# A change to a kernel

A Trainium2 kernel in raw Bass. Each change is traced through the code before it is run; then its result is given, and at the end why.

## The inputs

From the reference program:

~~~python
kernel_name = 'mk_adaln_ffn_d2_seqx_r4_a8d453'
~~~

The reference program's inputs, by name, type and shape:

~~~text
x: float32 [16, 256, 256]
cond_1024: float32 [16, 256]
L0_cond_router_W: float32 [512, 8]
L0_cond_router_bias: float32 [8]
L0_cond_w1: float32 [256, 512]
L0_cond_w3: float32 [256, 512]
L0_cond_w2: float32 [512, 256]
L0_cond_W1e: float32 [8, 256, 256]
L0_cond_W2e: float32 [8, 256, 256]
L0_ffn_gamma: float32 [256]
L0_ffn_beta: float32 [256]
L0_ffn_w_q: float32 [2048, 256]
L0_ffn_keys: float32 [8, 64, 2, 128]
L0_ffn_key_in: float32 [4096, 256]
L0_ffn_key_out: float32 [4096, 256]
L1_cond_Wx: float32 [256, 1024]
L1_cond_Wh: float32 [256, 1024]
L1_cond_b: float32 [1024]
L1_ffn_ln1_g: float32 [256]
L1_ffn_ln1_b: float32 [256]
L1_ffn_w_qkv: float32 [256, 768]
L1_ffn_b_qkv: float32 [768]
L1_ffn_w_o: float32 [256, 256]
L1_ffn_b_o: float32 [256]
L1_ffn_ln2_g: float32 [256]
L1_ffn_ln2_b: float32 [256]
L1_ffn_gate_w: float32 [256, 8]
L1_ffn_gate_b: float32 [8]
L1_ffn_W1: float32 [8, 256, 1024]
L1_ffn_b1: float32 [8, 1024]
L1_ffn_W2: float32 [8, 1024, 256]
L1_ffn_b2: float32 [8, 256]
~~~

## The kernel

This version passes the check below. Parts that the changes do not touch are left out, as marked.

~~~python
import concourse.bass as bass
from concourse import mybir
from contextlib import ExitStack
NB, T, D = 16, 256, 256
N = NB * T
class Program:
    def __init__(self, nc, ctx):
        self.nc, self.ctx = nc, ctx
        self.q = {k: [] for k in ("tensor", "vector", "scalar", "gpsimd", "sync")}
        self.sem = {k: ctx.enter_context(nc.semaphore("s_" + k)) for k in self.q}
        self.count = {k: 0 for k in self.q}
        self.seen = {k: {} for k in self.q}
        self.nsem = 0
        self.dma_count = {}
        self.dsems = []
    def wait(self, eng, after):
        for tok in after:
            if tok is None:
                continue
            sem, v = tok
            if self.seen[eng].get(id(sem), 0) < v:
                self.seen[eng][id(sem)] = v
                self.q[eng].append(lambda e, sem=sem, v=v: e.wait_ge(sem, v))
    def op(self, eng, f, *after, sig=True):
        self.wait(eng, after)
        if not sig:
            self.q[eng].append(f)
            return None
        self.count[eng] += 1
        s = self.sem[eng]
        self.q[eng].append(lambda e: f(e).then_inc(s, 1))
        return (s, self.count[eng])
    def new_sem(self, name):
        s = self.ctx.enter_context(self.nc.semaphore(name))
        self.dma_count[id(s)] = 0
        self.dsems.append(s)
        return s
    def dma(self, eng, out, in_, sem, *after):
        self.wait(eng, after)
        self.dma_count[id(sem)] += 16
        self.q[eng].append(lambda e: e.dma_start(out, in_).then_inc(sem, 16))
        return (sem, self.dma_count[id(sem)])
    def emit(self, block):
        for name in self.q:
            def body(e, items=self.q[name]):
                for f in items:
                    f(e)
            start = {"tensor": block.tensor, "vector": block.vector, "scalar": block.scalar,
                            "gpsimd": block.gpsimd, "sync": block.sync}[name]
            start(body)
class Arena:
    def __init__(self, t, words):
        self.t, self.words, self.at = t, words, 0
    def take(self, *dims, dt=None):
        n = 1
        for d in dims:
            n *= d
        half = dt is not None and mybir.dt.size(dt) == 2
        w = (n + 1) // 2 if half else n
        w = (w + 7) // 8 * 8
        v = self.t[:, self.at:self.at + w]
        self.at += w
        assert self.at <= self.words, (self.at, self.words)
        if dt is not None:
            v = v.bitcast(dt)
        v = v[:, 0:n]
        if len(dims) == 2:
            v = v.rearrange("p (a b) -> p a b", a=dims[0])
        elif len(dims) == 3:
            v = v.rearrange("p (a b c) -> p a b c", a=dims[0], b=dims[1])
        elif len(dims) == 4:
            v = v.rearrange("p (a b c d) -> p a b c d", a=dims[0], b=dims[1], c=dims[2])
        return v
def build(nc, I, out, dbg=None):
    f32, f16, u32 = mybir.dt.float32, mybir.dt.float16, mybir.dt.uint32
    ALU, ACT, AX = mybir.AluOpType, mybir.ActivationFunctionType, mybir.AxisListType
    WORDS = 53200
    ctx = ExitStack()
    with ctx:
        P = Program(nc, ctx)
        arena = Arena(ctx.enter_context(nc.sbuf_tensor("arena", [128, WORDS], f32)), WORDS)
        ps = ctx.enter_context(nc.psum_tensor("ps", [128, 4096], f32))
        x1d = nc.dram_tensor("x1_scratch", [T, NB, D], f32, kind="Internal").ap()
        x2d = nc.dram_tensor("x2_scratch", [32, 128, D], f32, kind="Internal").ap()
        xsd = nc.dram_tensor("xs_scratch", [9216, D], f32, kind="Internal").ap()
        ysd = nc.dram_tensor("ys_scratch", [9216, D], f32, kind="Internal").ap()
        op, dma = P.op, P.dma
        take = arena.take
        def take_at(at, *dims, dt=None):
            keep, arena.at = arena.at, at
            v = take(*dims, dt=dt)
            arena.at = keep
            return v
        def bank(b, n=1):
            return ps[:, 512 * b:512 * (b + n)]
        free = [()] * 8
        def mm(o, l, r, start, stop, *after, sig=False):
            return op("tensor", lambda e: e.matmul(o, l, r, start=start, stop=stop), *after, sig=sig)
        def tr(o, i, *after, sig=False):
            return op("tensor", lambda e: e.transpose(o, i, ident), *after, sig=sig)
        def act(o, i, fn, *after, bias=0.0, scale=1.0, acc=None):
            if acc is None:
                return op("scalar", lambda e: e.activation(o, i, fn, bias=bias, scale=scale), *after)
            return op("scalar", lambda e: e.activation(o, i, fn, bias=bias, scale=scale, accum_out=acc), *after)
        def tt(o, a, b, alu, *after):
            return op("vector", lambda e: e.tensor_tensor(o, a, b, alu), *after)
        def ts(o, a, s1, s2, o0, o1, *after):
            if o1 is None:
                return op("vector", lambda e: e.tensor_scalar(o, a, s1, None, o0), *after)
            return op("vector", lambda e: e.tensor_scalar(o, a, s1, s2, o0, o1), *after)
        def stt(o, a, s, b, o0, o1, *after):
            return op("vector", lambda e: e.scalar_tensor_tensor(o, a, s, b, o0, o1), *after)
        def cp(o, i, *after):
            return op("vector", lambda e: e.tensor_copy(o, i), *after)
        def red(o, i, alu, *after, neg=False):
            return op("vector", lambda e: e.tensor_reduce(o, i, AX.X, alu, negate=neg), *after)
        def mx8(o, i, *after):
            return op("vector", lambda e: e.max(o, i), *after)
        def ix8(o, m, v, *after):
            return op("vector", lambda e: e.max_index(o, m, v), *after)
        def recip(o, i, *after):
            return op("vector", lambda e: e.reciprocal(o, i), *after)
        def load(tile, name, *after, eng="sync"):
            s = P.new_sem("l_" + name)
            return dma(eng, tile, I[name], s, *after)
        def barrier():
            toks = [(P.sem[k], P.count[k]) for k in P.q if P.count[k]]
            for k in P.q:
                P.wait(k, toks)
        ident = take(128)
        t_id = load(ident, "ident")
        iota8 = take(8)
        t_i8 = load(iota8, "iota8")
        epst = take(1)
        t_eps = op("vector", lambda e: e.memset(epst, 1e-5))
        base = arena.at
# ... lines 137 to 141 left out
        def finish():
            P.wait("sync", [(v, P.dma_count[id(v)]) for v in P.dsems])
            P.emit(ctx.enter_context(nc.Block()))
        xcT = take(2, N)
# ... lines 146 to 150 left out
        w1, w3, w2 = take(2, 512), take(2, 512), take(4, 256)
        t_xT = {}
        def load_x(s, *after):
            t_xT[s] = dma("sync", xT[s % 2], I["xT"][:, :, 512 * s:512 * (s + 1)], s_xT[s % 2], *after)
# ... lines 155 to 159 left out
        TL = take(8)
# ... lines 161 to 172 left out
        free[0] = (t_TL,)
# ... lines 174 to 265 left out
        for k in P.q:
            P.wait(k, [t_zero])
        barrier()
        arena.at = after_a
# ... lines 270 to 292 left out
        wq, kT, Wh = take(16, 256), take(16, 64), take(2, 1024)
# ... lines 294 to 312 left out
        arena.at = mark
# ... lines 314 to 317 left out
        G = take(32, 128)
        X = take(128, 64, dt=f16)
# ... lines 320 to 328 left out
        Z = take(3, 2, 64)
# ... lines 330 to 342 left out
        free = [()] * 8
        V = {"X_read": None, "G": [None] * 16, "out": [None] * 16, "xW": [None, None], "xW_read": [None, None],
             "xr": {}, "x1s": [None, None], "x1_read": [None, None]}
        NBLK = 32
        def gdense(blk, jp):
            b = 2 + jp % 2
            for i in range(2):
                for k in range(2):
                    t = mm(bank(b)[:, 128 * i:128 * i + 128], kin[:, k, 2 * jp + i, :], xcT[:, k, 128 * blk:128 * blk + 128],
                           k == 0, k == 1, t_kin, *free[b], sig=(i == 1 and k == 1))
            V["G"][jp] = act(G[:, 2 * jp:2 * jp + 2, :], bank(b)[:, 0:256].rearrange("p (a b) -> p a b", a=2), ACT.Gelu,
                             t, V["out"][jp])
            free[b] = (V["G"][jp],)
        def sim_xn(blk):
            n0 = 128 * blk
            for c in range(2):
                V["xn"] = act(xn[:, c, :], xcT[:, c, n0:n0 + 128], ACT.Identity, t_ab, V.get("xn_read"),
                              bias=b_[:, c:c + 1], scale=a_[:, c:c + 1])
        def sim_mm(h):
            for k in range(2):
                t = mm(bank(h), xn[:, k, :], Kc[:, k, 512 * h:512 * h + 512], k == 0, k == 1, V["xn"], t_Kc,
                       *free[h], sig=(k == 1))
            V["xn_read"] = V["sim"] = t
# ... lines 366 to 403 left out
            def dup(v):
                return v.unsqueeze(1).to_broadcast([128, 2, 64])
# ... lines 406 to 425 left out
        def xbuild():
            for i in range(4):
                t3 = tt(X[:, 32 * i:32 * i + 32, :], iot, xh16[:, i].unsqueeze(1).to_broadcast([128, 32, 64]),
                        ALU.is_equal, V["sp"], t_iot, V["X_read"])
                yield 1
            t3 = tt(Y12[:, 1], iot, xl16.unsqueeze(1).to_broadcast([128, 32, 64]), ALU.is_equal, V["sp"])
            yield 1
            for i in range(2):
                t3 = tt(Y12[:, i], Y12[:, 1], wv[:, i].unsqueeze(1).to_broadcast([128, 32, 64]), ALU.mult, t3)
                yield 1
            V["X"] = t3
# ... lines 437 to 449 left out
        def outmm(jp):
            for j in (2 * jp, 2 * jp + 1):
                t = mm(bank(7)[:, 0:256], G[:, j, :], kout[:, j, :], j == 0, j == 31, V["A"], t_kout, *free[7],
                       sig=(j % 2 == 1))
            V["out"][jp] = t
        def x1_add(blk):
            bb = blk % 2
            t_x1 = tt(x1[:, bb], bank(7)[:, 0:256], xr[:, bb], ALU.add, V["out"][15], V["xr"][blk], V["x1s"][bb],
                      V["x1_read"][bb])
            V["x1s"][bb] = dma("sync", x1d[8 * blk:8 * blk + 8].rearrange("t b d -> (t b) d"), x1[:, bb], s_x1[bb], t_x1)
            if blk + 2 < NBLK:
                V["xr"][blk + 2] = dma("sync", xr[:, bb, :], I["xtb"][blk + 2], s_xr[bb], t_x1)
            V["x1"] = t_x1
        def x1_tr(blk):
            bb, n0 = blk % 2, 128 * blk
            for c in range(2):
                t = tr(bank(7)[:, 256 + 128 * c:384 + 128 * c], x1[:, bb, 128 * c:128 * c + 128], V["x1"], sig=(c == 1))
            V["x1_read"][bb] = t
            V["x1T"] = act(xcT[:, :, n0:n0 + 128], bank(7)[:, 256:512].rearrange("p (a b) -> p a b", a=2), ACT.Copy, t)
            free[7] = (V["x1"], V["x1T"])
        def xw(blk, hb):
            n0 = 128 * blk
            for c in range(4):
                for k in range(2):
                    t = mm(bank(7)[:, 128 * c:128 * c + 128], Wx[:, k, 512 * hb + 128 * c:512 * hb + 128 * c + 128],
                           xcT[:, k, n0:n0 + 128], k == 0, k == 1, V["x1T"], *free[7], sig=(k == 1 and c == 3))
            o = xW[:, blk % 2, :, 4 * hb:4 * hb + 4, :]
            t = tt(o, bank(7).rearrange("p (c t b) -> p t c b", c=4, b=16),
                   lb[:, 4 * hb:4 * hb + 4].unsqueeze(1).unsqueeze(3).to_broadcast([128, 8, 4, 16]), ALU.add, t,
                   V["xW_read"][blk % 2])
            free[7] = (t,)
            V["xW"][blk % 2] = t
        L = {"h": None, "c": t_c}
        def split_h(src, n, after):
            t = cp(h3[:, n, :, 0], src, after)
            L["h1"] = t
            t = tt(hr, src, h3[:, n, :, 0], ALU.subtract, t)
            t2 = cp(h3[:, n, :, 1], hr, t)
            L["h3"] = tt(h3[:, n, :, 2], hr, h3[:, n, :, 1], ALU.subtract, t2)
# ... lines 489 to 518 left out
        def drive(gen, steps, total):
            at, every = 0.0, total / max(1, len(steps))
            steps = list(steps)
            for w in gen:
                at += w
                while steps and at >= every:
                    at -= every
                    step(steps.pop(0))
            for s_ in steps:
                step(s_)
        def run(gen):
            for _ in gen:
                pass
# ... lines 532 to 577 left out
        ZAT = 9
# ... lines 579 to 587 left out
        for t_ in range(8 * NBLK - 8, 8 * NBLK):
            step(t_)
        t_x1s = list(V["x1s"])
        barrier()
        if dbg:
            dma("sync", dbg["hT"], xcT, P.new_sem("dbg1"))
        if dbg and dbg.get('upto') == 3:
            return finish()
        arena.at = after_a
        hall = take(32, 256)
        lnp = take(4, 2)
        qkv_at = arena.at
        wqkv, wo = take(2, 768), take(2, 256)
        bqk, msk = take(4), take(8)
        bv, bo = take(256), take(256)
        t_l = [load(lnp, "ln"), load(wqkv, "wqkv"), load(wo, "wo"), load(bqk, "bqk"), load(msk, "mask"), load(bv, "bv"),
               load(bo, "bo")]
        stt6, mv1, rstd = take(32, 6), take(32, 2), take(32)
        free = [()] * 8
        hT = xcT.rearrange("p c (t b) -> p c t b", b=16)
        for m in range(32):
            q, thf = m // 2, m % 2
            b = m % 4
            for c in range(2):
                t = tr(bank(b)[:, 128 * c:128 * c + 128], hT[:, c, 128 * thf:128 * thf + 128, q], *free[b],
                       sig=(c == 1))
            t = act(hall[:, m], bank(b)[:, 0:256], ACT.Copy, t, scale=0.5)
            free[b] = (t,)
            t = op("vector", lambda e, m=m: e.bn_stats(stt6[:, m], hall[:, m]), t)
            t = op("vector", lambda e, m=m: e.bn_aggr(mv1[:, m], stt6[:, m]), t)
        t = act(rstd, mv1[:, :, 1], ACT.Sqrt, t, t_eps, bias=epst)
        t_rstd = recip(rstd, rstd, t)
        barrier()
        arena_m = arena.at
        xh = take(2, 256)
        h1T = take(2, 256)
        qT, kT_ = [take(2, 256) for _ in range(2)], take(2, 256)
        kM = [take(16, 256) for _ in range(2)]
        vv = [take(2, 256) for _ in range(2)]
        NP = 4
        Pp = [take(2, 256) for _ in range(NP)]
        PT = [take(4, 128) for _ in range(NP)]
        nm = [take(2) for _ in range(NP)]
        sm = [take(2, 16) for _ in range(2)]
        rs = take(2, 16)
        on, oT = take(2, 256), take(2, 256)
        free = [()] * 8
        R = {k: None for k in ("xh", "h1T", "kT", "on", "oT")}
        Q = {"q": [None, None], "k": [None, None], "v": [None, None], "S": [None, None], "PV": [None, None],
             "rs": [None, None]}
        def pre(sq):
            i = sq % 2
            for j in range(2):
                m = 2 * sq + j
                t = ts(xh[:, j], hall[:, m], mv1[:, m, 0:1], rstd[:, m:m + 1], ALU.subtract, ALU.mult, t_rstd, R["xh"])
            yield
            for c in range(2):
                for j in range(2):
                    t1 = tr(bank(0)[:, 256 * c + 128 * j:256 * c + 128 * j + 128], xh[:, j, 128 * c:128 * c + 128], t,
                            *free[0], sig=(j == 1))
            R["xh"] = t1
            for c in range(2):
                t_n = act(h1T[:, c], bank(0)[:, 256 * c:256 * c + 256], ACT.Identity, t1, *t_l, R["h1T"],
                          bias=lnp[:, 1, c:c + 1], scale=lnp[:, 0, c:c + 1])
            free[0] = (t_n,)
            yield
            for c in (2, 3, 0, 1):
                for k in range(2):
                    t = mm(bank(0)[:, 0:256], wqkv[:, k, 128 * c:128 * c + 128], h1T[:, k], k == 0, k == 1, t_n,
                           *free[0], sig=(k == 1))
                if c < 2:
                    t = ts(qT[i][:, c], bank(0)[:, 0:256], bqk[:, c:c + 1], 0.25, ALU.add, ALU.mult, t, Q["S"][i])
                else:
                    t = act(kT_[:, c - 2], bank(0)[:, 0:256], ACT.Identity, t, R["kT"], bias=bqk[:, c:c + 1])
                    t_k = t
                free[0] = (t,)
                yield
            Q["q"][i] = t
            for h in range(16):
                t = op("gpsimd", lambda e, h=h: e.tensor_scalar(kM[i][:, h], kT_[:, h // 8], msk[:, h % 8:h % 8 + 1], None,
                                                                ALU.mult), t_k, Q["S"][i])
            Q["k"][i] = R["kT"] = t
            for j in range(2):
                for k in range(2):
                    t = mm(bank(0)[:, 0:256], h1T[:, k, 128 * j:128 * j + 128], wqkv[:, k, 512:768], k == 0, k == 1,
                           *free[0], sig=(k == 1))
                R["h1T"] = t
                t = tt(vv[i][:, j], bank(0)[:, 0:256], bv, ALU.add, t, Q["PV"][i])
                free[0] = (t,)
                yield
            Q["v"][i] = t
        def post(sq):
            i = sq % 2
            t = recip(rs, sm[i], Q["rs"][i])
            for qb in range(2):
                t_on = tt(on[:, qb].rearrange("p (a b) -> p a b", a=16),
                          bank(6 + i)[:, 256 * qb:256 * qb + 256].rearrange("p (a b) -> p a b", a=16),
                          rs[:, qb].unsqueeze(2).to_broadcast([128, 16, 16]), ALU.mult, t, Q["PV"][i], R["on"])
            free[6 + i] = (t_on,)
            yield
            yield
            for c in range(2):
                for j in range(2):
                    t1 = tr(bank(1)[:, 256 * c + 128 * j:256 * c + 128 * j + 128], on[:, j, 128 * c:128 * c + 128], t_on,
                            *free[1], sig=(j == 1))
            R["on"] = t1
            t_oT = act(oT, bank(1).rearrange("p (a b) -> p a b", a=2), ACT.Copy, t1, R["oT"])
            free[1] = (t_oT,)
            yield
            for j in range(2):
                for k in range(2):
                    t = mm(bank(1)[:, 256 * j:256 * j + 256], oT[:, k, 128 * j:128 * j + 128], wo[:, k], k == 0, k == 1,
                           t_oT, *free[1], sig=(k == 1))
            R["oT"] = t
            yield
            for j in range(2):
                m = 2 * sq + j
                t1 = tt(hall[:, m], bank(1)[:, 256 * j:256 * j + 256], hall[:, m], ALU.add, t)
                free[1] = (t1,)
                t1 = tt(hall[:, m], hall[:, m], bo, ALU.add, t1)
                t1 = op("vector", lambda e, m=m: e.bn_stats(stt6[:, m], hall[:, m]), t1)
                op("vector", lambda e, m=m: e.bn_aggr(mv1[:, m], stt6[:, m]), t1)
                yield
        t_e, t_pt, t_tr, t_pv = {}, {}, {}, {}
        def scores(n):
            sq, qb, p_ = n // 16, n // 8 % 2, n % 8
            i, c, b = sq % 2, p_ // 4, 2 + n % 2
            t = mm(bank(b), qT[i][:, c, 128 * qb:128 * qb + 128], kM[i][:, 2 * p_:2 * p_ + 2].rearrange("p a b -> p (a b)"),
                   True, True, Q["q"][i], Q["k"][i], *free[b], sig=True)
            if n % 16 == 15:
                Q["S"][i] = t
            nm_ = nm[n % NP]
            t1 = red(nm_, bank(b).rearrange("p (a b) -> p a b", a=2), ALU.max, t, t_e.get(n - NP), neg=True)
            for hh in range(2):
                t2 = act(Pp[n % NP][:, hh], bank(b)[:, 256 * hh:256 * hh + 256], ACT.Exp, t1, t_tr.get(n - NP),
                         Q["rs_read"][i], bias=nm_[:, hh:hh + 1], acc=sm[i][:, qb, 2 * p_ + hh:2 * p_ + hh + 1])
            free[b] = (t2,)
            t_e[n] = t2
            if n % 16 == 15:
                Q["rs"][i] = t2
        Q["rs_read"] = [None, None]
        def transposes(n):
            b = 4 + n % 2
            for a in range(4):
                t = tr(bank(b)[:, 128 * a:128 * a + 128], Pp[n % NP][:, a // 2, 128 * (a % 2):128 * (a % 2) + 128], t_e[n],
                       *free[b], sig=(a == 3))
            t_tr[n] = t
            t_pt[n] = cp(PT[n % NP], bank(b).rearrange("p (a b) -> p a b", a=4), t, t_pv.get(n - NP))
            free[b] = (t_pt[n],)
        def values(n):
            sq, qb, p_ = n // 16, n // 8 % 2, n % 8
            i = sq % 2
            for a in range(4):
                h, kb = 2 * p_ + a // 2, a % 2
                t = mm(bank(6 + i)[:, 256 * qb + 16 * h:256 * qb + 16 * h + 16], PT[n % NP][:, a],
                       vv[i][:, kb, 16 * h:16 * h + 16], kb == 0, kb == 1, t_pt[n], Q["v"][i], *free[6 + i], sig=(a == 3))
            t_pv[n] = t
            if n % 16 == 15:
                Q["PV"][i] = t
        for _ in pre(0):
            pass
        NU = 16 * 16
# ... lines 750 to 763 left out
                        pass
                    gq = post((n - 3) // 16)
            next(gp, None)
            next(gq, None)
        for _ in gq:
            pass
        barrier()
        if dbg and dbg.get('upto') == 4:
            return finish()
        NBK = 72
        Wr1, Wr2 = take_at(arena_m, 8, 2048), take_at(arena_m + 16384, 8, 2048)
        s_w = [P.new_sem(f"ew{i}") for i in range(2)]
        for e in range(8):
            t_w1 = dma("sync", Wr1[:, e], I["W1"][:, e].rearrange("p a b -> p (a b)"), s_w[0])
            t_w2 = dma("sync", Wr2[:, e], I["W2"][:, e].rearrange("p a b -> p (a b)"), s_w[1])
        arena.at = qkv_at
        gw, gb_ = take(2, 8), take(8)
        b1, b2 = take(8, 8), take(256)
        tri, ones = take(128), take(128)
        i72 = take(72)
        t_g = [load(gw, "gate_w", eng="scalar"), load(gb_, "gate_b", eng="scalar"), load(b1, "b1", eng="scalar"),
               load(b2[0:8], "b2", eng="scalar"), load(tri, "tri", eng="scalar"), load(i72, "iota72", eng="scalar")]
        t_one = op("vector", lambda e: e.memset(ones, 1.0))
        slot, g12, eid = take(2, 32, dt=u32), take(2, 32), take(72, dt=u32)
        assert arena.at <= qkv_at + 2048
        arena.at = base
        xh = [take(256) for _ in range(2)]
        h2 = [take(2, 128) for _ in range(2)]
        lgt, mm8, ii8, ii8f = take(32, 8), take(32, 8), take(32, 8, dt=u32), take(32, 8)
        o1, o2, oo, ew = take(32, 8), take(32, 8), take(32, 8), take(32, 8)
        dd = take(32)
        ewT = take(2, 128)
        cum, tot, pre_ = take(32, 8), take(32, 8), take(32, 8)
        cnt8, cntu, nb8, end8 = take(8), take(8, dt=u32), take(8), take(8)
        cmp_ = take(72, 8)
        sf = take(2, 32)
        eidf = take(72)
        xb = [take(256) for _ in range(4)]
        assert arena.at <= after_a
        free = [()] * 8
        t = act(rstd, mv1[:, :, 1], ACT.Sqrt, bias=epst)
        t_rstd = recip(rstd, rstd, t)
        t_xr2, t_h2r = [None, None], [None, None]
        for m in range(32):
            x_ = xh[m % 2]
            t = ts(x_, hall[:, m], mv1[:, m, 0:1], rstd[:, m:m + 1], ALU.subtract, ALU.mult, t_rstd, t_xr2[m % 2])
            b = m % 2
            for c in range(2):
                t1 = tr(bank(b)[:, 128 * c:128 * c + 128], x_[:, 128 * c:128 * c + 128], t, *free[b], sig=(c == 1))
            t_xr2[m % 2] = t1
            for c in range(2):
                t2 = act(h2[b][:, c], bank(b)[:, 128 * c:128 * c + 128], ACT.Identity, t1, t_h2r[b],
                         bias=lnp[:, 3, c:c + 1], scale=lnp[:, 2, c:c + 1])
            free[b] = (t2,)
            for k in range(2):
                t = mm(bank(2)[:, 8 * m:8 * m + 8], h2[b][:, k], gw[:, k], k == 0, k == 1, t2, *t_g, sig=(k == 1))
            t_h2r[b] = t
        t = tt(lgt, bank(2)[:, 0:256].rearrange("p (a b) -> p a b", b=8), gb_.unsqueeze(1).to_broadcast([128, 32, 8]),
               ALU.add, t)
        for m in range(32):
            t1 = mx8(mm8[:, m], lgt[:, m], t)
        for m in range(32):
            t2 = ix8(ii8[:, m], mm8[:, m], lgt[:, m], t1)
        t = cp(ii8f, ii8, t2)
        io = iota8.unsqueeze(1).to_broadcast([128, 32, 8])
        t2 = tt(o1, ii8f[:, :, 0:1].to_broadcast([128, 32, 8]), io, ALU.is_equal, t)
        t2 = tt(o2, ii8f[:, :, 1:2].to_broadcast([128, 32, 8]), io, ALU.is_equal, t)
        t_oo = tt(oo, o1, o2, ALU.add, t2)
        oof = oo.rearrange("p a b -> p (a b)")
        t = mm(bank(3)[:, 0:256], tri, oof, True, True, t_oo, sig=True)
        t3 = mm(bank(4)[:, 0:256], ones, oof, True, True, t_oo, t_one, sig=True)
        g1, g2 = g12[:, 0], g12[:, 1]
        t1 = tt(dd, mm8[:, :, 1], mm8[:, :, 0], ALU.subtract, t_oo)
        t1 = act(g2, dd, ACT.Exp, t1)
        t_cum = cp(cum, bank(3)[:, 0:256].rearrange("p (a b) -> p a b", b=8), t)
        t_tot = cp(tot, bank(4)[:, 0:256].rearrange("p (a b) -> p a b", b=8), t3)
        for e in range(8):
            t = op("vector", lambda v, e=e: v.tensor_tensor_scan(pre_[:, :, e], ones[:, 0:32], tot[:, :, e], 0.0, ALU.mult,
                                                                 ALU.add), t_tot, t_one)
        t = ts(cnt8, pre_[:, 31, :], 127.0, None, ALU.add, None, t)
        t = cp(cntu, cnt8, t)
        t = ts(cntu, cntu, 7, None, ALU.logical_shift_right, None, t)
        t = cp(nb8, cntu, t)
        t_end = op("vector", lambda v: v.tensor_tensor_scan(end8, ones[:, 0:8], nb8, 0.0, ALU.mult, ALU.add), t)
        t = tt(nb8, end8, nb8, ALU.subtract, t_end)
        t = ts(nb8, nb8, 128.0, None, ALU.mult, None, t)
        t = tt(pre_, pre_, tot, ALU.subtract, t)
        t = tt(cum, cum, pre_, ALU.add, t)
        t = tt(cum, cum, nb8.unsqueeze(1).to_broadcast([128, 32, 8]), ALU.add, t)
        for i, o_ in enumerate((o1, o2)):
            t2 = tt(pre_, cum, o_, ALU.mult, t)
            t = red(sf[:, i], pre_, ALU.add, t2)
        t_slot = cp(slot, sf, t)
        t = tt(cmp_, end8.unsqueeze(1).to_broadcast([128, 72, 8]), i72.unsqueeze(2).to_broadcast([128, 72, 8]), ALU.is_le,
               t_slot)
        t = red(eidf, cmp_, ALU.add, t)
        t = ts(eidf, eidf, 7.0, None, ALU.min, None, t)
        t_eid = cp(eid, eidf, t)
        t1 = ts(g1, g2, 1.0, None, ALU.add, None, t1)
        t1 = recip(g1, g1, t1)
        t1 = tt(g2, g2, g1, ALU.mult, t1)
        t2 = tt(o1, o1, g1.unsqueeze(2).to_broadcast([128, 32, 8]), ALU.mult, t1)
        t2 = tt(o2, o2, g2.unsqueeze(2).to_broadcast([128, 32, 8]), ALU.mult, t2)
        t_ewt = tt(ew, o1, o2, ALU.add, t2)
        s_i = [P.new_sem(f"xi{i}") for i in range(4)]
        s_o = [P.new_sem(f"xo{i}") for i in range(4)]
        s_sc = P.new_sem("scatter")
        t_er = [None, None]
        t_o = [None] * 4
        t_sc = None
        for m in range(32):
            t_n = ts(xh[m % 2], hall[:, m], mv1[:, m, 0:1], rstd[:, m:m + 1], ALU.subtract, ALU.mult, t_rstd, *t_xr2)
            b, i = m % 2, m % 4
            q, thf = m // 2, m % 2
            t = tr(bank(b)[0:8, 0:128], ew[:, m], t_ewt, *free[b], sig=True)
            t = act(ewT[0:8, b], bank(b)[0:8, 0:128], ACT.Copy, t, t_er[b])
            free[b] = (t,)
            t = mm(bank(5 + b)[:, 0:256], ewT[0:8, b], b2[0:8], True, True, t, *free[5 + b], *t_g, sig=True)
            t_er[b] = t
            t_x = dma("scalar", xb[i], x1d[128 * thf:128 * thf + 128, q, :], s_i[i], t_o[i])
            t = tt(xb[i], bank(5 + b)[:, 0:256], xb[i], ALU.add, t, t_x)
            free[5 + b] = (t,)
            t = tt(xb[i], xb[i], hall[:, m], ALU.add, t)
            t_o[i] = dma("scalar", x2d[m], xb[i], s_o[i], t)
            t = cp(hall[:, m], xh[m % 2], t, t_n)
            for k in range(2):
                P.wait("gpsimd", (t, t_slot, t_zero))
                P.dma_count[id(s_sc)] += 16
                P.q["gpsimd"].append(lambda e, m=m, k=k: e.indirect_dma_start(
                    xsd, bass.IndirectOffsetOnAxis(ap=slot[:, k, m:m + 1], axis=0), hall[:, m], None).then_inc(s_sc, 16))
        t_sc = (s_sc, P.dma_count[id(s_sc)])
        t_x2 = list(t_o)
        for k in P.q:
            P.wait(k, [t_sc, *t_x2])
        barrier()
        arena.at = base
        Wb1, Wb2 = [take(2, 1024) for _ in range(2)], [take(8, 256) for _ in range(2)]
        assert arena.at <= after_a
        arena.at = after_a
        NX = 4
        xs = [take(256) for _ in range(NX)]
        hb = [take(2, 128) for _ in range(2)]
        hid = [take(8, 128) for _ in range(2)]
        yb = [take(256) for _ in range(NX)]
        bb1 = [take(8) for _ in range(2)]
        assert arena.at <= after_a + 8192
        s_xs = [P.new_sem(f"xs{i}") for i in range(NX)]
        s_y = [P.new_sem(f"y{i}") for i in range(NX)]
        free = [()] * 8
        E = {"xs": {}, "xsr": [None] * NX, "w": {}, "w1r": [None, None], "w2r": [None, None], "br": [(), ()],
             "hb": {}, "hbr": [None, None], "hid": {}, "hidr": [None, None], "y": [None] * NX}
        def xs_load(n):
            E["xs"][n] = dma("sync", xs[n % NX], xsd[128 * n:128 * n + 128, :], s_xs[n % NX], E["xsr"][n % NX], t_sc)
        def copies(n):
            i = n % 2
            P.wait("vector", (t_w1, t_eid, E["w1r"][i], *E["br"][i]))
            P.wait("scalar", (t_w2, t_eid, E["w2r"][i]))
            hold = {}
            def first(e):
                hold["r"] = e.value_load(eid[0:1, n:n + 1], min_val=0, max_val=7)
                return e.tensor_copy(Wb1[i].rearrange("p a b -> p (a b)").unsqueeze(1), Wr1[:, bass.ds(hold["r"], 1)])
            def second(e):
                r = e.value_load(eid[0:1, n:n + 1], min_val=0, max_val=7)
                return e.activation(Wb2[i].rearrange("p a b -> p (a b)").unsqueeze(1), Wr2[:, bass.ds(r, 1)], ACT.Copy)
            op("vector", first)
            t = op("vector", lambda e: e.tensor_copy(bb1[i].unsqueeze(1), b1[:, bass.ds(hold["r"], 1)]))
            E["w"][n] = (t, op("scalar", second))
        def head(n):
            i = n % 2
            for c in range(2):
                t = tr(bank(i)[:, 128 * c:128 * c + 128], xs[n % NX][:, 128 * c:128 * c + 128], E["xs"][n], *free[i],
                       sig=(c == 1))
            E["xsr"][n % NX] = t
            for c in range(2):
                E["hb"][n] = act(hb[i][:, c], bank(i)[:, 128 * c:128 * c + 128], ACT.Identity, t, E["hbr"][i],
                                 bias=lnp[:, 3, c:c + 1], scale=lnp[:, 2, c:c + 1])
            free[i] = (E["hb"][n],)
        def up(n):
            i = n % 2
            for f in range(8):
                b = 2 + 2 * i + f // 4
                o = bank(b)[:, 128 * (f % 4):128 * (f % 4) + 128]
                for k in range(2):
                    t = mm(o, Wb1[i][:, k, 128 * f:128 * f + 128], hb[i][:, k], k == 0, k == 1, E["w"][n][0], E["hb"][n],
                           *free[b], sig=(k == 1))
                if f == 3:
                    for g in range(4):
                        t1 = ts(hid[i][:, g], bank(b)[:, 128 * g:128 * g + 128], bb1[i][:, g:g + 1], 0.0, ALU.add, ALU.max,
                                t, E["hidr"][i])
                    free[b] = (t1,)
                if f == 7:
                    for g in range(4):
                        t2 = act(hid[i][:, 4 + g], bank(b)[:, 128 * g:128 * g + 128], ACT.Relu, t, E["hidr"][i], E["w"][n][0],
                                 bias=bb1[i][:, 4 + g:5 + g])
                    free[b] = (t2,)
            E["w1r"][i] = E["hbr"][i] = t
            E["br"][i] = (t1, t2)
            E["hid"][n] = (t1, t2)
        def down(n):
            i = n % 2
            o = bank(6 + i)[:, 0:256]
            for f in range(8):
                t = mm(o, hid[i][:, f], Wb2[i][:, f], f == 0, f == 7, *E["hid"][n], E["w"][n][1], *free[6 + i], sig=(f == 7))
            E["w2r"][i] = E["hidr"][i] = t
            t = cp(yb[n % NX], o, t, E["y"][n % NX])
            free[6 + i] = (t,)
            E["y"][n % NX] = dma("sync", ysd[128 * n:128 * n + 128, :], yb[n % NX], s_y[n % NX], t)
        for n in range(3):
            xs_load(n)
        copies(0)
        copies(1)
        head(0)
        for n in range(NBK + 1):
            if n < NBK:
                if n + 1 < NBK:
                    head(n + 1)
                up(n)
            if n:
                down(n - 1)
            if n and n + 1 < NBK:
                copies(n + 1)
            if n + 3 < NBK:
                xs_load(n + 3)
        t_ys = list(E["y"])
        NG = 4
        ya = [take(2, 256) for _ in range(NG)]
        xo = [take(256) for _ in range(NG)]
        s_g = [P.new_sem(f"g{i}") for i in range(NG)]
        s_x2 = [P.new_sem(f"x2{i}") for i in range(NG)]
        s_out = [P.new_sem(f"out{i}") for i in range(NG)]
        t_gr, t_out = [None] * NG, [None] * NG
        for m in range(32):
            q, thf = m // 2, m % 2
            i = m % NG
            for k in range(2):
                P.wait("gpsimd", (t_gr[i], *t_ys))
                P.dma_count[id(s_g[i])] += 16
                P.q["gpsimd"].append(lambda e, m=m, k=k, i=i: e.indirect_dma_start(
                    ya[i][:, k], None, ysd, bass.IndirectOffsetOnAxis(ap=slot[:, k, m:m + 1], axis=0)).then_inc(s_g[i], 16))
            t_y = (s_g[i], P.dma_count[id(s_g[i])])
            t = dma("sync", xo[i], x2d[m], s_x2[i], t_out[i], *t_x2)
            t = stt(xo[i], ya[i][:, 0], g12[:, 0, m:m + 1], xo[i], ALU.mult, ALU.add, t, t_y)
            t = stt(xo[i], ya[i][:, 1], g12[:, 1, m:m + 1], xo[i], ALU.mult, ALU.add, t)
            t_gr[i] = t
            t_out[i] = dma("sync", out[q, 128 * thf:128 * thf + 128, :], xo[i], s_out[i], t)
        finish()
def layout(i):
    import numpy as np
    def kp(a, k):
        return np.ascontiguousarray(a.reshape(k, 128, *a.shape[1:]).swapaxes(0, 1))
    def rep(a):
        return np.ascontiguousarray(np.broadcast_to(a.reshape(1, -1), (128, a.size)))
    x = i["x"]
    cond = i["cond_1024"]
    cT = kp(np.ascontiguousarray(cond.T), 2)
    d = {
        "xT": kp(np.ascontiguousarray(x.transpose(2, 1, 0)).reshape(256, N), 2),
        "xtb": np.ascontiguousarray(x.transpose(1, 0, 2)).reshape(32, 128, 256),
        "condT": np.ascontiguousarray(np.tile(cT, (1, 1, 8))),
        "h0T": cT,
        "rW": kp(i["L0_cond_router_W"], 4),
        "rb": rep(i["L0_cond_router_bias"]),
        "w1": kp(i["L0_cond_w1"], 2), "w3": kp(i["L0_cond_w3"], 2), "w2": kp(i["L0_cond_w2"], 4),
        "W1e": np.ascontiguousarray(i["L0_cond_W1e"].reshape(8, 2, 128, 256).transpose(2, 0, 1, 3)),
        "W2e": np.ascontiguousarray(i["L0_cond_W2e"].reshape(8, 2, 128, 256).transpose(2, 0, 1, 3)),
        "gamma": np.ascontiguousarray(i["L0_ffn_gamma"].reshape(2, 128).T),
        "beta": np.ascontiguousarray(i["L0_ffn_beta"].reshape(2, 128).T),
        "wq": kp(i["L0_ffn_w_q"], 16),
        "keysT": np.ascontiguousarray(i["L0_ffn_keys"].transpose(3, 2, 0, 1).reshape(128, 16, 64)),
        "kinT": np.ascontiguousarray(i["L0_ffn_key_in"].reshape(128, 32, 2, 128).transpose(3, 2, 1, 0)),
        "kout": i["L0_ffn_key_out"].reshape(128, 32, 256),
        "Wx": kp(i["L1_cond_Wx"], 2), "Wh": kp(i["L1_cond_Wh"], 2),
        "lb": np.ascontiguousarray(i["L1_cond_b"].reshape(8, 128).T),
        "ln": np.ascontiguousarray(np.stack([i["L1_ffn_ln1_g"], i["L1_ffn_ln1_b"], i["L1_ffn_ln2_g"], i["L1_ffn_ln2_b"]])
                                   .reshape(4, 2, 128).transpose(2, 0, 1)),
        "wqkv": kp(i["L1_ffn_w_qkv"], 2),
        "bqk": np.ascontiguousarray(i["L1_ffn_b_qkv"][:512].reshape(4, 128).T),
        "bv": rep(i["L1_ffn_b_qkv"][512:]),
        "wo": kp(i["L1_ffn_w_o"], 2), "bo": rep(i["L1_ffn_b_o"]),
        "gate_w": kp(i["L1_ffn_gate_w"], 2), "gate_b": rep(i["L1_ffn_gate_b"]),
        "W1": np.ascontiguousarray(i["L1_ffn_W1"].reshape(8, 2, 128, 1024).transpose(2, 0, 1, 3)),
        "b1": np.ascontiguousarray(i["L1_ffn_b1"].reshape(8, 8, 128).transpose(2, 0, 1)),
        "W2": np.ascontiguousarray(i["L1_ffn_W2"].reshape(8, 8, 128, 256).transpose(2, 0, 1, 3)),
        "b2": i["L1_ffn_b2"],
        "ident": np.eye(128, dtype=np.float32),
        "tri": np.triu(np.ones((128, 128), np.float32), 1),
        "iota72": np.tile(np.arange(72, dtype=np.float32), (128, 1)),
        "iota8": np.tile(np.arange(8, dtype=np.float32), (128, 1)),
        "iota32": np.ascontiguousarray(np.broadcast_to(np.arange(32, dtype=np.float16)[None, :, None], (128, 32, 64))),
        "mask": (np.arange(128)[:, None] // 16 == np.arange(8)[None, :]).astype(np.float32),
    }
    return d
def kernel(**inputs):
# ... lines 1057 to 1061 left out
    for name, a in layout({k: np.asarray(v) for k, v in inputs.items()}).items():
        a = np.ascontiguousarray(a)
        arrays[f"in_{name}"] = a
        ins[name] = nc.dram_tensor(f"in_{name}", a.shape, mybir.dt.from_np(a.dtype), kind="ExternalInput").ap()
    out = nc.dram_tensor("out_0", (NB, T, D), mybir.dt.float32, kind="ExternalOutput").ap()
# ... lines 1067 to 1070 left out
~~~

## The check

Each version is built for the chip and then run in the instruction-level simulator with its race detector on. The run must end, and the outputs must be finite and agree with the reference within bounds. A version can fail by a data race, a semaphore race, a deadlock, NaN or inf, wrong values, a read of memory that it has not written, or a refusal by the build. The simulator fills memory that was never written with NaN and refuses most reads of bytes that still belong to an earlier tile.

## Change 1, to the kernel above

~~~diff
--- before.py
+++ after.py
@@ -602,6 +602,9 @@
         bv, bo = take(256), take(256)
         t_l = [load(lnp, "ln"), load(wqkv, "wqkv"), load(wo, "wo"), load(bqk, "bqk"), load(msk, "mask"), load(bv, "bv"),
                load(bo, "bo")]
+        gw, gb_ = take(2, 8), take(8)
+        t_g = [load(gw, "gate_w"), load(gb_, "gate_b")]
+        lgt = take(32, 8)
         stt6, mv1, rstd = take(32, 6), take(32, 2), take(32)
         free = [()] * 8
         hT = xcT.rearrange("p c (t b) -> p c t b", b=16)
@@ -631,8 +634,14 @@
         sm = [take(2, 16) for _ in range(2)]
         rs = take(2, 16)
         on, oT = take(2, 256), take(2, 256)
+        h2 = take(2, 256)
+        NXB = 4
+        xb = [take(256) for _ in range(NXB)]
+        s_i = [P.new_sem(f"xi{i}") for i in range(NXB)]
+        s_o = [P.new_sem(f"xo{i}") for i in range(NXB)]
+        t_xo = [None] * NXB
         free = [()] * 8
-        R = {k: None for k in ("xh", "h1T", "kT", "on", "oT")}
+        R = {k: None for k in ("xh", "h1T", "kT", "on", "oT", "h2")}
         Q = {"q": [None, None], "k": [None, None], "v": [None, None], "S": [None, None], "PV": [None, None],
              "rs": [None, None]}
         def pre(sq):
@@ -700,14 +709,47 @@
                            t_oT, *free[1], sig=(k == 1))
             R["oT"] = t
             yield
+            t_x = []
+            for j in range(2):
+                x = (2 * sq + j) % NXB
+                t_x.append(dma("sync", xb[x], x1d[128 * j:128 * j + 128, sq, :], s_i[x], t_xo[x]))
             for j in range(2):
                 m = 2 * sq + j
+                x = m % NXB
                 t1 = tt(hall[:, m], bank(1)[:, 256 * j:256 * j + 256], hall[:, m], ALU.add, t)
                 free[1] = (t1,)
                 t1 = tt(hall[:, m], hall[:, m], bo, ALU.add, t1)
-                t1 = op("vector", lambda e, m=m: e.bn_stats(stt6[:, m], hall[:, m]), t1)
-                op("vector", lambda e, m=m: e.bn_aggr(mv1[:, m], stt6[:, m]), t1)
+                t2 = op("vector", lambda e, m=m: e.bn_stats(stt6[:, m], hall[:, m]), t1)
+                t3 = tt(xb[x], xb[x], hall[:, m], ALU.add, t1, t_x[j])
+                t_xo[x] = dma("sync", x2d[m], xb[x], s_o[x], t3)
+                t1 = op("vector", lambda e, m=m: e.bn_aggr(mv1[:, m], stt6[:, m]), t2)
                 yield
+            m = 2 * sq
+            t1 = act(rstd[:, m:m + 2], mv1[:, m:m + 2, 1], ACT.Sqrt, t1, bias=epst)
+            t1 = recip(rstd[:, m:m + 2], rstd[:, m:m + 2], t1)
+            for m in (2 * sq, 2 * sq + 1):
+                t2 = ts(hall[:, m], hall[:, m], mv1[:, m, 0:1], rstd[:, m:m + 1], ALU.subtract, ALU.mult, t1)
+            yield
+            yield
+            for c in range(2):
+                for j in range(2):
+                    t = tr(bank(1)[:, 256 * c + 128 * j:256 * c + 128 * j + 128], hall[:, 2 * sq + j, 128 * c:128 * c + 128],
+                           t2, *free[1], sig=(j == 1))
+            for c in range(2):
+                t1 = act(h2[:, c], bank(1)[:, 256 * c:256 * c + 256], ACT.Identity, t, R["h2"],
+                         bias=lnp[:, 3, c:c + 1], scale=lnp[:, 2, c:c + 1])
+            free[1] = (t1,)
+            yield
+            for j in range(2):
+                for k in range(2):
+                    t = mm(bank(1)[:, 8 * j:8 * j + 8], h2[:, k, 128 * j:128 * j + 128], gw[:, k], k == 0, k == 1, t1, *t_g,
+                           *free[1], sig=(j == 1 and k == 1))
+            R["h2"] = t
+            t = tt(lgt[:, 2 * sq:2 * sq + 2], bank(1)[:, 0:16].rearrange("p (a b) -> p a b", b=8),
+                   gb_.unsqueeze(1).to_broadcast([128, 2, 8]), ALU.add, t)
+            free[1] = (t,)
+            Q["lg"] = t
+            yield
         t_e, t_pt, t_tr, t_pv = {}, {}, {}, {}
         def scores(n):
             sq, qb, p_ = n // 16, n // 8 % 2, n % 8
@@ -767,6 +809,10 @@
             next(gq, None)
         for _ in gq:
             pass
+        t_lg = Q["lg"]
+        t_x2 = list(t_xo)
+        for k in P.q:
+            P.wait(k, t_x2)
         barrier()
         if dbg and dbg.get('upto') == 4:
             return finish()
@@ -777,49 +823,25 @@
             t_w1 = dma("sync", Wr1[:, e], I["W1"][:, e].rearrange("p a b -> p (a b)"), s_w[0])
             t_w2 = dma("sync", Wr2[:, e], I["W2"][:, e].rearrange("p a b -> p (a b)"), s_w[1])
         arena.at = qkv_at
-        gw, gb_ = take(2, 8), take(8)
-        b1, b2 = take(8, 8), take(256)
+        b1 = take(8, 8)
         tri, ones = take(128), take(128)
         i72 = take(72)
-        t_g = [load(gw, "gate_w", eng="scalar"), load(gb_, "gate_b", eng="scalar"), load(b1, "b1", eng="scalar"),
-               load(b2[0:8], "b2", eng="scalar"), load(tri, "tri", eng="scalar"), load(i72, "iota72", eng="scalar")]
+        t_g = [load(b1, "b1", eng="scalar"), load(tri, "tri", eng="scalar"), load(i72, "iota72", eng="scalar")]
         t_one = op("vector", lambda e: e.memset(ones, 1.0))
         slot, g12, eid = take(2, 32, dt=u32), take(2, 32), take(72, dt=u32)
         assert arena.at <= qkv_at + 2048
         arena.at = base
-        xh = [take(256) for _ in range(2)]
-        h2 = [take(2, 128) for _ in range(2)]
-        lgt, mm8, ii8, ii8f = take(32, 8), take(32, 8), take(32, 8, dt=u32), take(32, 8)
-        o1, o2, oo, ew = take(32, 8), take(32, 8), take(32, 8), take(32, 8)
+        mm8, ii8, ii8f = take(32, 8), take(32, 8, dt=u32), take(32, 8)
+        o1, o2, oo = take(32, 8), take(32, 8), take(32, 8)
         dd = take(32)
-        ewT = take(2, 128)
         cum, tot, pre_ = take(32, 8), take(32, 8), take(32, 8)
         cnt8, cntu, nb8, end8 = take(8), take(8, dt=u32), take(8), take(8)
         cmp_ = take(72, 8)
         sf = take(2, 32)
         eidf = take(72)
-        xb = [take(256) for _ in range(4)]
         assert arena.at <= after_a
         free = [()] * 8
-        t = act(rstd, mv1[:, :, 1], ACT.Sqrt, bias=epst)
-        t_rstd = recip(rstd, rstd, t)
-        t_xr2, t_h2r = [None, None], [None, None]
-        for m in range(32):
-            x_ = xh[m % 2]
-            t = ts(x_, hall[:, m], mv1[:, m, 0:1], rstd[:, m:m + 1], ALU.subtract, ALU.mult, t_rstd, t_xr2[m % 2])
-            b = m % 2
-            for c in range(2):
-                t1 = tr(bank(b)[:, 128 * c:128 * c + 128], x_[:, 128 * c:128 * c + 128], t, *free[b], sig=(c == 1))
-            t_xr2[m % 2] = t1
-            for c in range(2):
-                t2 = act(h2[b][:, c], bank(b)[:, 128 * c:128 * c + 128], ACT.Identity, t1, t_h2r[b],
-                         bias=lnp[:, 3, c:c + 1], scale=lnp[:, 2, c:c + 1])
-            free[b] = (t2,)
-            for k in range(2):
-                t = mm(bank(2)[:, 8 * m:8 * m + 8], h2[b][:, k], gw[:, k], k == 0, k == 1, t2, *t_g, sig=(k == 1))
-            t_h2r[b] = t
-        t = tt(lgt, bank(2)[:, 0:256].rearrange("p (a b) -> p a b", b=8), gb_.unsqueeze(1).to_broadcast([128, 32, 8]),
-               ALU.add, t)
+        t = t_lg
         for m in range(32):
             t1 = mx8(mm8[:, m], lgt[:, m], t)
         for m in range(32):
@@ -830,7 +852,7 @@
         t2 = tt(o2, ii8f[:, :, 1:2].to_broadcast([128, 32, 8]), io, ALU.is_equal, t)
         t_oo = tt(oo, o1, o2, ALU.add, t2)
         oof = oo.rearrange("p a b -> p (a b)")
-        t = mm(bank(3)[:, 0:256], tri, oof, True, True, t_oo, sig=True)
+        t = mm(bank(3)[:, 0:256], tri, oof, True, True, t_oo, *t_g, sig=True)
         t3 = mm(bank(4)[:, 0:256], ones, oof, True, True, t_oo, t_one, sig=True)
         g1, g2 = g12[:, 0], g12[:, 1]
         t1 = tt(dd, mm8[:, :, 1], mm8[:, :, 0], ALU.subtract, t_oo)
@@ -862,39 +884,16 @@
         t1 = ts(g1, g2, 1.0, None, ALU.add, None, t1)
         t1 = recip(g1, g1, t1)
         t1 = tt(g2, g2, g1, ALU.mult, t1)
-        t2 = tt(o1, o1, g1.unsqueeze(2).to_broadcast([128, 32, 8]), ALU.mult, t1)
-        t2 = tt(o2, o2, g2.unsqueeze(2).to_broadcast([128, 32, 8]), ALU.mult, t2)
-        t_ewt = tt(ew, o1, o2, ALU.add, t2)
-        s_i = [P.new_sem(f"xi{i}") for i in range(4)]
-        s_o = [P.new_sem(f"xo{i}") for i in range(4)]
         s_sc = P.new_sem("scatter")
-        t_er = [None, None]
-        t_o = [None] * 4
-        t_sc = None
+        P.wait("gpsimd", (t_slot, t_zero))
         for m in range(32):
-            t_n = ts(xh[m % 2], hall[:, m], mv1[:, m, 0:1], rstd[:, m:m + 1], ALU.subtract, ALU.mult, t_rstd, *t_xr2)
-            b, i = m % 2, m % 4
-            q, thf = m // 2, m % 2
-            t = tr(bank(b)[0:8, 0:128], ew[:, m], t_ewt, *free[b], sig=True)
-            t = act(ewT[0:8, b], bank(b)[0:8, 0:128], ACT.Copy, t, t_er[b])
-            free[b] = (t,)
-            t = mm(bank(5 + b)[:, 0:256], ewT[0:8, b], b2[0:8], True, True, t, *free[5 + b], *t_g, sig=True)
-            t_er[b] = t
-            t_x = dma("scalar", xb[i], x1d[128 * thf:128 * thf + 128, q, :], s_i[i], t_o[i])
-            t = tt(xb[i], bank(5 + b)[:, 0:256], xb[i], ALU.add, t, t_x)
-            free[5 + b] = (t,)
-            t = tt(xb[i], xb[i], hall[:, m], ALU.add, t)
-            t_o[i] = dma("scalar", x2d[m], xb[i], s_o[i], t)
-            t = cp(hall[:, m], xh[m % 2], t, t_n)
             for k in range(2):
-                P.wait("gpsimd", (t, t_slot, t_zero))
                 P.dma_count[id(s_sc)] += 16
                 P.q["gpsimd"].append(lambda e, m=m, k=k: e.indirect_dma_start(
                     xsd, bass.IndirectOffsetOnAxis(ap=slot[:, k, m:m + 1], axis=0), hall[:, m], None).then_inc(s_sc, 16))
         t_sc = (s_sc, P.dma_count[id(s_sc)])
-        t_x2 = list(t_o)
         for k in P.q:
-            P.wait(k, [t_sc, *t_x2])
+            P.wait(k, [t_sc])
         barrier()
         arena.at = base
         Wb1, Wb2 = [take(2, 1024) for _ in range(2)], [take(8, 256) for _ in range(2)]
@@ -906,28 +905,30 @@
         hid = [take(8, 128) for _ in range(2)]
         yb = [take(256) for _ in range(NX)]
         bb1 = [take(8) for _ in range(2)]
+        b2r = take(8, 256)
         assert arena.at <= after_a + 8192
+        t_b2 = load(b2r, "b2")
         s_xs = [P.new_sem(f"xs{i}") for i in range(NX)]
         s_y = [P.new_sem(f"y{i}") for i in range(NX)]
         free = [()] * 8
-        E = {"xs": {}, "xsr": [None] * NX, "w": {}, "w1r": [None, None], "w2r": [None, None], "br": [(), ()],
+        E = {"xs": {}, "xsr": [None] * NX, "w1": {}, "w2": {}, "w1r": [None, None], "w2r": [None, None], "br": [(), ()],
              "hb": {}, "hbr": [None, None], "hid": {}, "hidr": [None, None], "y": [None] * NX}
         def xs_load(n):
             E["xs"][n] = dma("sync", xs[n % NX], xsd[128 * n:128 * n + 128, :], s_xs[n % NX], E["xsr"][n % NX], t_sc)
-        def copies(n):
+        reg = {}
+        def copy1(n):
             i = n % 2
-            P.wait("vector", (t_w1, t_eid, E["w1r"][i], *E["br"][i]))
-            P.wait("scalar", (t_w2, t_eid, E["w2r"][i]))
-            hold = {}
             def first(e):
-                hold["r"] = e.value_load(eid[0:1, n:n + 1], min_val=0, max_val=7)
-                return e.tensor_copy(Wb1[i].rearrange("p a b -> p (a b)").unsqueeze(1), Wr1[:, bass.ds(hold["r"], 1)])
+                reg[n] = e.value_load(eid[0:1, n:n + 1], min_val=0, max_val=7)
+                return e.tensor_copy(Wb1[i].rearrange("p a b -> p (a b)").unsqueeze(1), Wr1[:, bass.ds(reg[n], 1)])
+            op("vector", first, t_w1, t_eid, E["w1r"][i], *E["br"][i])
+            E["w1"][n] = op("vector", lambda e: e.tensor_copy(bb1[i].unsqueeze(1), b1[:, bass.ds(reg[n], 1)]))
+        def copy2(n):
+            i = n % 2
             def second(e):
                 r = e.value_load(eid[0:1, n:n + 1], min_val=0, max_val=7)
                 return e.activation(Wb2[i].rearrange("p a b -> p (a b)").unsqueeze(1), Wr2[:, bass.ds(r, 1)], ACT.Copy)
-            op("vector", first)
-            t = op("vector", lambda e: e.tensor_copy(bb1[i].unsqueeze(1), b1[:, bass.ds(hold["r"], 1)]))
-            E["w"][n] = (t, op("scalar", second))
+            E["w2"][n] = op("scalar", second, t_w2, t_eid, E["w2r"][i])
         def head(n):
             i = n % 2
             for c in range(2):
@@ -944,7 +945,7 @@
                 b = 2 + 2 * i + f // 4
                 o = bank(b)[:, 128 * (f % 4):128 * (f % 4) + 128]
                 for k in range(2):
-                    t = mm(o, Wb1[i][:, k, 128 * f:128 * f + 128], hb[i][:, k], k == 0, k == 1, E["w"][n][0], E["hb"][n],
+                    t = mm(o, Wb1[i][:, k, 128 * f:128 * f + 128], hb[i][:, k], k == 0, k == 1, E["w1"][n], E["hb"][n],
                            *free[b], sig=(k == 1))
                 if f == 3:
                     for g in range(4):
@@ -953,7 +954,7 @@
                     free[b] = (t1,)
                 if f == 7:
                     for g in range(4):
-                        t2 = act(hid[i][:, 4 + g], bank(b)[:, 128 * g:128 * g + 128], ACT.Relu, t, E["hidr"][i], E["w"][n][0],
+                        t2 = act(hid[i][:, 4 + g], bank(b)[:, 128 * g:128 * g + 128], ACT.Relu, t, E["hidr"][i], E["w1"][n],
                                  bias=bb1[i][:, 4 + g:5 + g])
                     free[b] = (t2,)
             E["w1r"][i] = E["hbr"][i] = t
@@ -963,29 +964,30 @@
             i = n % 2
             o = bank(6 + i)[:, 0:256]
             for f in range(8):
-                t = mm(o, hid[i][:, f], Wb2[i][:, f], f == 0, f == 7, *E["hid"][n], E["w"][n][1], *free[6 + i], sig=(f == 7))
+                t = mm(o, hid[i][:, f], Wb2[i][:, f], f == 0, f == 7, *E["hid"][n], E["w2"][n], *free[6 + i], sig=(f == 7))
             E["w2r"][i] = E["hidr"][i] = t
-            t = cp(yb[n % NX], o, t, E["y"][n % NX])
+            t = op("vector", lambda e: e.tensor_tensor(yb[n % NX].unsqueeze(1), o.unsqueeze(1), b2r[:, bass.ds(reg[n], 1)],
+                                                       ALU.add), t, t_b2, E["y"][n % NX])
             free[6 + i] = (t,)
             E["y"][n % NX] = dma("sync", ysd[128 * n:128 * n + 128, :], yb[n % NX], s_y[n % NX], t)
         for n in range(3):
             xs_load(n)
-        copies(0)
-        copies(1)
+        copy1(0)
         head(0)
         for n in range(NBK + 1):
             if n < NBK:
                 if n + 1 < NBK:
                     head(n + 1)
+                    copy1(n + 1)
+                copy2(n)
                 up(n)
             if n:
                 down(n - 1)
-            if n and n + 1 < NBK:
-                copies(n + 1)
             if n + 3 < NBK:
                 xs_load(n + 3)
         t_ys = list(E["y"])
-        NG = 4
+        arena.at = base
+        NG = 8
         ya = [take(2, 256) for _ in range(NG)]
         xo = [take(256) for _ in range(NG)]
         s_g = [P.new_sem(f"g{i}") for i in range(NG)]
@@ -1044,7 +1046,7 @@
         "W1": np.ascontiguousarray(i["L1_ffn_W1"].reshape(8, 2, 128, 1024).transpose(2, 0, 1, 3)),
         "b1": np.ascontiguousarray(i["L1_ffn_b1"].reshape(8, 8, 128).transpose(2, 0, 1)),
         "W2": np.ascontiguousarray(i["L1_ffn_W2"].reshape(8, 8, 128, 256).transpose(2, 0, 1, 3)),
-        "b2": i["L1_ffn_b2"],
+        "b2": rep(i["L1_ffn_b2"]).reshape(128, 8, 256),
         "ident": np.eye(128, dtype=np.float32),
         "tri": np.triu(np.ones((128, 128), np.float32), 1),
         "iota72": np.tile(np.arange(72, dtype=np.float32), (128, 1)),
~~~

### Trace

**1. The diff, in order.**
- `gw`, `gb_`, `lgt` are allocated behind `bo`; `t_g` loads go on sync.
- `h2`, four `xb`, and semaphores `xi*`, `xo*` are added to the attention phase; `R["h2"]` is new.
- `post` gains x1d loads, x2d stores, per-sequence rstd, in-place normalisation of `hall`, transposes and gate matmuls in bank 1, and a write of `lgt`.
- After attention, `t_x2` is waited on by every queue.
- The router drops its own norm, logits and bias matmul; `b1`, `tri`, `i72` stay at `qkv_at`.
- The scatter loop reads `hall` directly.
- `b2r` is added; `copies` becomes `copy1`/`copy2`; `down` adds `b2r` through `reg[n]`.
- `ya`, `xo` move to `base` with NG 8; the layout of `b2` changes.

**2. Space.** From `after_a` to `arena_m`: hall 8192, lnp 8, wqkv 1536, wo 512, bqk and msk 16, bv and bo 512, gw/gb_ 24, lgt 256, stt6/mv1/rstd 288, giving 11344 words. `Wr1` and `Wr2` add 32768, giving 44112. `base` is 128+8+8=144 if the left-out lines before `xcT` take nothing, and `xcT` takes 8192, so `after_a` is at least 8336. That floor gives 52448 of 53200 words: 209792 of 212800 bytes. The growth is 280 words and the room at the floor is 752 words. Small allocations left out may use part of it; the exact total cannot be formed.

**3. Do the router tiles cover live gate data?** At `qkv_at`: b1 64, tri 128, ones 128, i72 72, slot 64, g12 64, eid 72, total 592. `gw` begins at `qkv_at+2576` and `lgt` at 2600. `assert arena.at <= qkv_at + 2048` keeps them apart, so `lgt` survives.

**4. Attention xb slots.** sq=0 uses slots 0,1; sq=1 uses 2,3; sq=2 returns to 0,1; sq=15 uses 2,3. A load waits `t_xo[x]`. `t3` waits `t1, t_x[j]`, and the store waits `t3`. Each `xi` semaphore goes 16, 32, ... 128, and the next load cannot start before the earlier store completed, which followed the vector's wait on the earlier load. No two increments of one semaphore overlap. `t_x2 = list(t_xo)` holds four tokens of 128, waited on before `Wr2` overwrites `xb`.

**5. Who orders x1d?** The loads `dma("sync", xb[x], x1d[...], s_i[x], t_xo[x])` wait on nothing for sq=0 and 1. The stores of blocks 28 and 29 are waited on by `x1_add(30)` and `x1_add(31)` through `V["x1s"][bb]`. The stores of blocks 30 and 31 write rows 240 to 255; `t_x1s` records them, but no printed line waits on it before `finish`. The load for j=1 reads rows 128 to 255. `barrier()` covers only compute semaphores. Before the change the read stood on scalar, which had waited `*t_l`, loads issued on sync behind those stores. Now both sides are on sync, with the whole 32-step `hall` loop and a barrier between them. The Trainium skill's page on DMA bandwidth and descriptors says that the same queue does not order a read behind a write; only the completion semaphore does. The gap is therefore real by that rule. The old reader also lacked a direct wait on these stores, and its path through `t_l` carried only if completions on one queue are taken in order. A checker taking sync DMAs in queue order accepts both forms. This stays an open risk; data should land long before the load, since 64 transposes and 32 evacuations intervene.

**6. rstd and normalisation.** For sq=0, columns 0:2 of `mv1` are written by two `bn_aggr`; `t1` is the later. The Sqrt waits on it, `recip` waits on the Sqrt, and `ts` waits on `recip`. Earlier vector readers of `hall`, `bn_stats` and `t3`, have lower counts than `recip`, so they are complete. `pre(1)` reads columns 2:4, which `post(0)` leaves alone. For sq=15 the columns are 30:32. `x2d` gets attention plus x1 before `hall` is normalised.

**7. Bank 1.** Order: transposes of `on`, `oT` copy, output matmuls, two adds, new transposes, h2 activations, gate matmuls, `lgt` add. The transposes wait `t2` and `*free[1]`, the j=1 add. The gate matmuls wait on the last h2 activation. They write columns 0:8 and 8:16; j=1 with start clears the bank's bits only, and the j=0 group is already closed, so its data stays. `free[1] = (t,)` guards the next `post`. `R["h2"]` guards h2.

**8. Is `gb_` ready for vector?** The PE waits both `t_g` tokens before the gate matmul, and vector waits on that matmul. This covers it. `lnp` was awaited by scalar in `pre`.

**9. Trip budget.** `post` now has 10 yields: 2, 1, 1, 2, 2, 1, 1. Sixteen units pass per sequence. The driving lines are partly left out, but the tail `for _ in gq` drains the last one, so `Q["lg"]` is that of sq=15, and its vector count covers all logits.

**10. Router waits.** Removing the old loop removes the waits on `t_g`. The `tri` matmul now carries `*t_g`; vector waits on that matmul at `t_cum`, before reading `i72` and later `b1`. The scatter waits `t_slot, t_zero`; `hall` was settled at the barrier. After scatter every queue waits `t_sc`.

**11. b2r.** xs 1024, hb 512, hid 2048, yb 1024, bb1 16, b2r 2048: 6672 of 8192. The load follows the wait on `t_sc`, so scatter no longer reads `hall`. The source is 128×8×256. The add has one PSUM and one SBUF input and an SBUF output, legal for vector. Gates sum each expert's y with its b2, matching the former `ew` matmul.

**12. Does reg[n] exist and last?** Emission runs in queue order: `copy1(n)` precedes `down(n)`, and `copy1(n+1)`, `copy1(n+2)` lie between. `n` is a parameter of `down`, so the lambda binds properly. Each trip makes a separate value; about three are live, against one before. The printed lines show no explicit rewrite of a value's register.

**13. Expert loop, cycles.** n=0: head(1), copy1(1), copy2(0), up(0). n=1: copy1(2) waits up(0) and `br[0]`; copy2(1) has no earlier reader; down(0) follows up(1). n=36: copy1(37) waits up(35), and copy2(36) waits down(34), issued in trip 35. n=72: only down(71). Every wait but that of the y store, which is on the same trip's vector add, points to an earlier trip's work, or to PE work whose inputs come from queues not blocked by it. No cycle forms.

**14. Reuse at base.** `ya` takes 4096 words, exactly the two Wb1; `xo` takes 2048, exactly Wb2[0]. Gathers wait `*t_ys`, which includes y(71), behind down(71). An `xo` load has only `t_x2`, long satisfied: can it overwrite Wb2[0] early? Sync first passed the wait of the y(71) store on the vector add, which waited on down(71). Matmuls finish in program order by the Trainium skill's TensorE page, so down(70)'s reads of Wb2[0] are finished too.

**15. Weighing.** Step 5 is the only access without a direct wait, and the riskiest; the `Wr2` space is next. The former reader also had no direct wait on those two stores, and its single indirect path rests on the queue order that would also order the new read. Values, banks, slots and reuse close. The forecast is a pass, with a data race as the main alternative.

Verdict before the run: it passes the check (chance of passing: 70 in 100).

### Result

The version failed with a data race.

~~~text
RaceCondition: Single-core race (core 0)
READ(x1_scratch) without proper synchronization with prior op WRITE(x1_scratch) that updates x10 to 256, but this READ only waited on x10 >= 240. Both are SDMA packets (numbered per (queue, engine) ring, over the whole run, in the order their producers registered them): prior is packets on HWDGE queue of SP (qSPDynamicHW) engines 0,1,2,3,4,5,6,7,8,9,10,11,12,13,14,15 (#91 on engine 0); current is packets on HWDGE queue of SP (qSPDynamicHW) engines 0,1,2,3,4,5,6,7,8,9,10,11,12,13,14,15 (#103 on engine 0): the two DMAs spray these bytes over their engines differently (or the simulator does not k [cut]
Prior Instruction I-54956 :  SP DMACopy wait:S[s_vector]>=5637 out=[dt.float32@x1_scratch_set+983040:[[256, 128], [1, 256]]] in=[dt.float32@arena_set+46856:[[53200, 128], [1, 256]]] queue=qSPDynamicHW mode=Copy oob_is_err=True cce_op=AluOpType.bypass single_packet=False ant_dge_precooked=True  update:S[x10]+=16
Current Instruction I-54975 :  SP DMACopy out=[dt.float32@arena_set+37472:[[53200, 128], [1, 256]]] in=[dt.float32@x1_scratch_set+524288:[[4096, 128], [1, 256]]] queue=qSPDynamicHW mode=Copy oob_is_err=True cce_op=AluOpType.bypass single_packet=False ant_dge_precooked=True  update:S[xi1]+=16
~~~

## Trying a fix

Step 5 found this fault: the prior write is block 30's store (offset 983040, completing x10 at 256), and the current read is the sq=0, j=1 load signalling xi1. `x1_add(30)` waited only for 240. The load needs both final tokens in `t_x1s`.

~~~diff
--- before.py
+++ after.py
@@ -713,5 +713,5 @@
             for j in range(2):
                 x = (2 * sq + j) % NXB
-                t_x.append(dma("sync", xb[x], x1d[128 * j:128 * j + 128, sq, :], s_i[x], t_xo[x]))
+                t_x.append(dma("sync", xb[x], x1d[128 * j:128 * j + 128, sq, :], s_i[x], t_xo[x], *t_x1s))
             for j in range(2):
                 m = 2 * sq + j
~~~

Sync will wait for the last store of each x1 buffer before its first x1d load. Earlier stores on each semaphore were already awaited, so blocks 0 to 31 are covered. Both stores are issued before the wait and depend on no later work, so no cycle arises. No memory or semaphore is added. A second race in the in-place normalisation, expert loop or reuse at `base` could still appear, but their printed waits close. Chance of passing: 88 in 100.

The patched version passed the check.

The run confirms that the read of `x1d` was unordered behind the last stores and that nothing else in the patched version trips the check; it was not run on a chip. The patch cures the fault. It orders slightly more than the fault asks: the first j=0 load, of rows 0 to 127, now waits on both stores too. A `P.wait("sync", t_x1s)` beside the `barrier()` after them could serve instead.

## Why change 1 failed

The Trainium skill's DMA page gives the rule: a DMA that reads what an earlier DMA wrote needs the earlier one's completion semaphore. Before the change, scalar issued this read after waiting on `*t_l`, loads queued behind the stores; 128-partition ones such as `wqkv` use all 16 engines, which made that wait cover them. In the changed kernel sync has passed no wait that covers these stores, so on a chip the read is unordered and stale data is possible.

The trace in hindsight. Step 5 found the pair, then let it go: "A checker taking sync DMAs in queue order accepts both forms." That was assumed against the skill rule it had just cited, and "data should land long before the load" is timing, not ordering. One row shows it. If the store is split by partition as the page's swizzle splits a transfer into 128 partitions, row 240 of sequence 0 is stored from partition 0 on engine 0, while the load puts it in partition 112 on engine 12, and nothing is ordered across engines. Within one ring a read after an earlier write would not be ordered either.

Step 5 is right that the old reader had no direct wait, but false in saying that its path through `t_l` "carried only if completions on one queue are taken in order". The skill page says that each engine's semaphore increment lands only after every earlier write from that engine, so full counts on 16-engine loads issued after the stores were real protection. Step 15 repeats the slip: that path does not rest on an order "that would also order the new read". Its claim that step 5 is "the only access without a direct wait" is false too, since step 8 covers vector's read of `gb_` only through the PE's wait; that access is still ordered.

Step 2's open total can be settled. Offset 37472 for `xb[1]`, less 17792 words, gives `arena_m` 19680 and `after_a` 8336, hence 52448 of 53200.

To carry over. When a DRAM scratch read moves to another queue or an earlier phase, list the completion waits that the old reader's queue had passed and require the new queue to have passed, itself or through a chain of waits, one that covers the last stores. One queue does not order a DMA's read after an earlier DMA's write, whether the bytes fall to the same engine or to different ones.
